# A change to a kernel

A Trainium2 kernel in raw Bass. Each change is traced through the code before it is run; then its result is given, and at the end why.

## The inputs

From the reference program:

~~~python
kernel_name = 'mk_gnn_preln_d4_gnn_r8_c9e156'
~~~

The reference program's inputs, by name, type and shape:

~~~text
x: float32 [6250, 64]
src: int32 [206250]
dst: int32 [206250]
edge_attr_8: float32 [206250, 8]
edge_type_16: int32 [206250]
edge_weight: float32 [206250]
L0_gnn_basis_msg_wt: float32 [64, 64, 16]
L0_gnn_basis_msg_bias: float32 [64, 16]
L0_gnn_basis_self_wt: float32 [64, 64, 16]
L0_gnn_basis_self_bias: float32 [64, 16]
L0_gnn_lin_comb: float32 [1, 16]
L1_gnn_weight: float32 [16, 64, 64]
L3_gnn_W_src: float32 [64, 64]
L3_gnn_b_src: float32 [64]
L3_gnn_W_tgt: float32 [64, 64]
L3_gnn_b_tgt: float32 [64]
L3_gnn_W_edge: float32 [64, 8]
L3_gnn_b_edge: float32 [64]
L3_gnn_W1: float32 [64, 192]
L3_gnn_b1: float32 [64]
L3_gnn_W2: float32 [32, 64]
L3_gnn_b2: float32 [32]
L3_gnn_W3: float32 [1, 32]
L3_gnn_b3: float32 [1]
~~~

## The kernel

This version passes the check below. Parts that the changes do not touch are left out, as marked.

~~~python
from contextlib import ExitStack
import concourse.bass as bass
from concourse import mybir
F32 = mybir.dt.float32
I32 = mybir.dt.int32
I16 = mybir.dt.int16
BF16 = mybir.dt.bfloat16
ALU = mybir.AluOpType
ACT = mybir.ActivationFunctionType
AX = mybir.AxisListType
P = 128
LN_EPS = 1e-5
L2_EPS = 1e-12
NEG_SLOPE = 0.01
G = 8
R = 4
def gnn_kernel(nc, x, src, dst, edge_attr, etype, eweight, msg_wt, msg_b, self_wt, self_b, lin, rel_w,
               W_src, b_src, W_tgt, b_tgt, W_edge, b_edge, W1, b1, W2, b2, W3, b3, out):
    N, D = x.shape
    E = src.shape[0]
    EA = edge_attr.shape[1]
    NREL = rel_w.shape[0]
    NBASE = msg_wt.shape[2]
    H2 = W2.shape[0]
    NODE_BLOCKS = -(-N // P)
    BG = 4
    NJ = -(-NODE_BLOCKS // BG)
    NB = NJ * BG
    NP = NB * P
    TILES = -(-E // P)
    assert NJ % 2 == 1 and NJ >= 5
    NC = -(-(TILES + NODE_BLOCKS - 1) // P)
    STEPS = NC * P
    assert STEPS % (G * R) == 0 and D == 64 and G * EA == 64 and H2 == 32
    NG = STEPS // G
    PAD_DST = NODE_BLOCKS * P - 1
    assert PAD_DST >= N
    DA = D + 1
    NH = 3
    assert NC % 2 == 1 and NC >= 5
    assert NB * P + P < 2 ** 15
    LN_SPLIT = 3 * BG
    RW1 = -(-(3 * P + 1) // 16) * 16
    RW = RW1 + EA * P
    QCOL = (3 + EA) * P
    EDGE = 2
    KP = 64
    KC = NODE_BLOCKS * P // KP
    COLS = KP * KC
    assert COLS == NODE_BLOCKS * P and KC <= P and P % 2 == 0
    NCH = -(-(TILES + PAD_DST + 1) // P)
    ITER = NC * P // (G * R)
    SUBS = P // G
    PER_TURN = (3, 2, 3, 2)
    BODY = 16
    PER_BODY = BODY * sum(PER_TURN) // SUBS
    BODIES = ITER // BODY
    TAIL = ITER - BODIES * BODY
    TAIL_TURN = 2
    BUILT0 = BODIES * PER_BODY + TAIL * R * TAIL_TURN // SUBS
    FIRST = (0, BUILT0)
    CHUNKS = (BUILT0, NCH - BUILT0)
    assert BODY * sum(PER_TURN) == PER_BODY * SUBS and PER_BODY % 2 == 0 and TAIL * R * TAIL_TURN % SUBS == 0
    assert BUILT0 % 2 == 0 and CHUNKS[1] == BODIES * PER_BODY and BODIES > 2 and TAIL >= 3 and NCH < KP
    QS = SUBS // R
    RW2 = 4 * P + 3
    HALF0 = -(-NODE_BLOCKS // 2)
    HALF1 = NODE_BLOCKS - HALF0
    BUFS = 4
    EVS = 8
    RS = 9
    GQ = -(-TILES // G)
    PER_SLOT = [len(range(r, GQ, R)) for r in range(R)]
    assert NODE_BLOCKS - 1 <= (RS - 3) * G and GQ % (RS * R) >= R and GQ * G <= STEPS
    with ExitStack() as ctx:
        def sb(name, shape, dt=F32):
            return ctx.enter_context(nc.sbuf_tensor(name, shape, dt))
        def sem(name):
            return ctx.enter_context(nc.semaphore(name))
        def dram(name, shape, dt=F32):
            return nc.dram_tensor(name, shape, dt).ap()
# ... lines 82 to 91 left out
        X = sb("X", [P, NB * D])
        H = sb("H", [P, NB * DA])
        pair = sb("pair", [P, 2, NB * D])
        TMP = pair[:, 0, :]
        AG = pair[:, 1, :]
        Xv = X[:].rearrange("p (b f) -> p b f", f=D)
# ... lines 98 to 100 left out
        ET = TMP[:, 0:HALF0 * P]
# ... lines 102 to 113 left out
        def part(words):
            used[0] += words
            assert used[0] <= BUFS * COLS
            return arena[:, used[0] - words:used[0]]
        ring = part(max(RS * G * D, R * G * 2 * D))
        gat = ring[:, 0:R * G * 2 * D].rearrange("p (r f) -> p r f", r=R)
        S_flat = part(2 * G * P)
        S = S_flat.rearrange("p (h k n) -> p h k n", h=2, k=G)
        ST0 = used[0]
        ST_flat = part(2 * G * P)
        ST = ST_flat[:, 0:G * P].bitcast(BF16).rearrange("p (h k n) -> p h k n", h=2, k=G)
        TO = part(BG * NREL * D)
# ... lines 126 to 132 left out
        T3 = arena[:, t3_0:t3_0 + t3_words].bitcast(BF16).rearrange("p (x f) -> p x f", x=3)
# ... lines 134 to 142 left out
        HS = part(2 * BG * DA).rearrange("p (h f) -> p h f", h=2)
        HT = part(2 * BG * P).rearrange("p (h f) -> p h f", h=2)
# ... lines 145 to 177 left out
        WR = sb("WR", [2 * D, NREL * D])
# ... lines 179 to 221 left out
        stage0 = ev[:].rearrange("p u f -> p (u f)")[:, 0:BG * D]
        ZW = EA * P // 2
        zeros = pc_flat[:, STEPS + D * NBASE:STEPS + D * NBASE + 688].bitcast(I32)
        ps = [ctx.enter_context(nc.psum_tensor(f"ps{i}", [P, 512], F32)) for i in range(8)]
        SEMS = """
# ... lines 227 to 229 left out
            half_ps half_mv proj_mv nrm_in nrm_out idx_ok pc_ok rec2_out beg_oh beg_ps off_in off_ps tile_in tile_ps iota_ok
            tix_ok row_d recs_in oh_ok q_ps q_ok recT cols_ok ohp_ok lhs_ok bmm bev l1_done emb_ok emb_out hop_mm sum_ok ev_a ev_d
            hop_T ag_a ag_d
            mm_ok S_ok acc_ok esc_ok ST_ok t3_ok ones_ok tb_ok pre_ps low1_ok h1_ok h2_ps h2_sum low2_ok h2_ok e_ps ge_ok
            acc_done rows_ps pass_ok out_in
            """.split()
        sems = {n: sem(n) for n in SEMS}
# ... lines 237 to 240 left out
        rows_in = [sem(f"rows_in{r}") for r in range(R)]
        attr_in = [sem(f"attr_in{r}") for r in range(R)]
        tab_out = [sem(f"tab_out{h}") for h in range(2)]
        def has_nodes(j, b):
            return not isinstance(j, int) or j * BG + b < NODE_BLOCKS
        def blocks_done(j, b):
            return BG - b if not has_nodes(j, b + 1) else 1
# ... lines 248 to 251 left out
        s_ = sems
        FULL = E // STEPS
        REST = E - FULL * STEPS
        NFULL = N // P
        NREST = N - NFULL * P
        TF = E // P
        EREST = (E - TF * P) * EA
        assert 0 < EREST and STEPS - TF - 1 <= P
        RC, RJ = REST // P, REST % P
        EVEN = FULL // 16 * 16
        assert 0 < RC < NC and RJ > 0 and 0 < EVEN < FULL
        def load_edges(eng, view, a, semaphore):
            for p0, p1 in ((0, EVEN), (EVEN, FULL)):
                eng.dma_start(view[p0:p1], a[p0 * STEPS:p1 * STEPS].rearrange("(p c j) -> p c j", c=NC, j=P)).then_inc(semaphore, 16)
            last = a[FULL * STEPS:E]
            eng.dma_start(view[FULL:FULL + 1, 0:RC, :], last[0:RC * P].rearrange("(p c j) -> p c j", p=1, j=P)).then_inc(semaphore, 16)
            eng.dma_start(view[FULL:FULL + 1, RC, 0:RJ], last[RC * P:REST].rearrange("(p j) -> p j", p=1)).then_inc(semaphore, 16)
        FLAT = [[(f, c) for c in range(c0, c0 + 4)] for f in range(2) for c0 in range(0, NC - 1, 4)] + [[(0, NC - 1), (1, NC - 1)]]
        assert NC % 4 == 1 and len(FLAT) <= 7
        def wait(eng, semaphore, value):
            if not isinstance(value, int) or value > 0:
                eng.wait_ge(semaphore, value)
        def turns(eng, n, body):
            body(0)
            with eng.Fori(1, n - 1) as i:
                body(i)
            body(n - 1)
        def message_turns(n, eng, body):
            def place(c0, o):
                return c0 + (FIRST[n] + o // SUBS), o % SUBS, (FIRST[n] + o // SUBS) % 2
            def whole(b):
                for k in range(BODY):
                    at = [k * sum(PER_TURN) + sum(PER_TURN[:r]) for r in range(R)]
                    body(b * BODY + k, [[place(b * PER_BODY, at[r] + t) for t in range(PER_TURN[r])] for r in range(R)])
            whole(0)
            with eng.Fori(1, BODIES) as b:
                whole(b)
            for k in range(TAIL):
                row = TAIL_TURN if n == 0 else 0
                body(BODIES * BODY + k, [[place(BODIES * PER_BODY, (k * R + r) * row + t) for t in range(row)] for r in range(R)])
        def next_chunk(row, pos):
            for c, at, h in row:
                if at == pos:
                    return c + 1, 1 - h
            return None
        def column_turns(eng, body):
            body(0, 0)
            with eng.Fori(0, (NC - 3) // 2) as i:
                for h in range(2):
                    body(i * 2 + (h + 1), 1 - h)
            body(NC - 2, 1)
            body(NC - 1, 0)
        @block.sync
        def _(sp):
# ... lines 306 to 341 left out
            sp.dma_start(rec2_d.rearrange("(p c) j -> p c j", c=NC), rec2f).then_inc(s_["rec2_out"], 16)
            def tables(n, tab, width):
                hb = BG // 2
                def group(j):
                    for h in range(2):
                        sp.wait_ge(s_["proj_mv"], (n * NJ + j) * BG + (h + 1) * hb)
                        if not isinstance(j, int):
                            sp.sem_inc(s_["turns_begun"], 1)
                        sp.dma_start(tab.rearrange("(p b) f -> p b f", p=P)[:, bass.ds(j * BG + h * hb, hb), :],
                                     (stage0 if n == 0 else TO)[:, h * hb * width:(h + 1) * hb * width].rearrange("p (b f) -> p b f", f=width)).then_inc(tab_out[h], 16)
                turns(sp, NJ, group)
            tables(0, tab0, D)
            def column_out(c, h):
                sp.wait_ge(s_["stair_f"], c + 1)
                sp.dma_start(rel_d[bass.ds(c * P, P), :], fld16[h]).then_inc(stair_o[h], 16)
                sp.wait_ge(s_["stair_e"], c + 1)
                sp.dma_start(attr_s[bass.ds(c * (P // G), P // G), :, :, :].rearrange("g q (t a) e -> (g q t) (a e)", t=2), eo[h]).then_inc(attr_o[h], 16)
# ... lines 359 to 367 left out
            def matrix_rows(c):
                wait(sp, s_["recT"], c)
                sp.reg_load([t0_reg], t0R[0:1, bass.ds(c, 1)])
                t0 = sp.snap(t0_reg, min_val=0, max_val=STEPS - P)
                sp.dma_start(recs, rec2_d[bass.ds(t0, P), :]).then_inc(s_["recs_in"], 16)
# ... lines 373 to 375 left out
            def matrix_out(n):
                def quarters(c):
                    matrix_rows(c + 1)
                    for r in range(R):
                        sp.wait_ge(s_["bev"], c * SUBS + (r + 1) * QS)
                        if not isinstance(c, int):
                            sp.sem_inc(s_["turns_begun"], 1)
                        rows = P // R * COLS
                        sp.dma_start(B_d[bass.ds(c * (P * COLS) + r * rows, rows)].rearrange("(i q x) -> q i x", q=P, x=KC),
                                     stg[:, r % 2, :].rearrange("p (i x) -> p i x", x=KC)).then_inc(b_out[r % 2], 16)
                with sp.Fori(FIRST[n], FIRST[n] + CHUNKS[n]) as c:
                    quarters(c)
            matrix_out(0)
            tables(1, tab1, NREL * D)
            matrix_out(1)
            for h in range(2):
                sp.wait_ge(tab_out[h], 32 * NJ)
                sp.wait_ge(b_out[h], NCH * 2 * 16)
            sp.wait_ge(s_["l1_done"], 1)
            for m in range(NH):
                for c in range(NCH):
                    u = m * NCH + c
                    wait(sp, s_["hop_mm"], u - BUFS + 1)
                    sp.dma_start(Bb[:, u % BUFS, :], B_d[c * P * COLS:(c + 1) * P * COLS].rearrange("(p x) -> p x", p=P)).then_inc(b_in[u % BUFS], 16)
            tables(2, tab3, 2 * D)
            sp.wait_ge(s_["proj_mv"], 3 * NJ * BG)
            def edge_rows(i):
                for r in range(R):
                    g = i * R + r
                    wait(sp, s_["ST_ok"], g - R + 1)
                    sp.dma_start(raw[:, r, :], rel_d[bass.ds(g * G, G), :].rearrange("(u k) e -> u (k e)", u=1)
                                 .to_broadcast([P, G * P])).then_inc(rows_in[r], 16)
                    if isinstance(g, int) and g == 0:
                        sp.wait_ge(s_["ones_ok"], 1)
                    wait(sp, s_["pre_ps"], g - R + 1)
                    sp.dma_start(attrT[0:2 * EA, r, :].rearrange("p (q e) -> p q e", e=P), attr_s[bass.ds(g, 1), :, :, :].rearrange("g q m e -> m (g q) e")).then_inc(attr_in[r], 16)
            for h in range(2):
                sp.wait_ge(tab_out[h], 48 * NJ)
            turns(sp, NG // R, edge_rows)
            sp.wait_ge(s_["pass_ok"], -(-NODE_BLOCKS // 8))
            sp.dma_start(out[0:NFULL * P, :].rearrange("(b p) f -> p b f", p=P), Xv[:, 0:NFULL, :]).then_inc(s_["out_in"], 16)
            sp.dma_start(out[NFULL * P:N, :], Xv[0:NREST, NFULL, :]).then_inc(s_["out_in"], 16)
            sp.wait_ge(s_["out_in"], 32)
        @block.gpsimd
        def _(pool):
            pool.iota(iotaI[:], [[1, P]], base=0, channel_multiplier=0).then_inc(s_["pool_const"], 1)
            pool.iota(iotaPi[:], [[0, 1]], base=0, channel_multiplier=1).then_inc(s_["pool_const"], 1)
            pool.memset(ident[:], 0.0).then_inc(s_["pool_const"], 1)
            pool.memset(lower[:], 1.0).then_inc(s_["pool_const"], 1)
            pool.wait_ge(s_["pool_const"], 4)
            pool.affine_select(out=ident[:], in_=ident[:], compare_op=ALU.not_equal, fill=1.0, base=0,
                               pattern=[[-1, P]], channel_multiplier=1).then_inc(s_["pool_const"], 1)
            pool.affine_select(out=lower[:], in_=lower[:], compare_op=ALU.is_gt, fill=0.0, base=0,
                               pattern=[[1, P]], channel_multiplier=-1).then_inc(s_["pool_const"], 1)
            pool.iota(tile_i[:], [[P, NC]], base=0, channel_multiplier=1).then_inc(s_["pool_const"], 1)
            pool.iota(stepVi[:], [[P, NCH + 1]], base=0, channel_multiplier=1).then_inc(s_["pool_const"], 1)
            pool.wait_ge(s_["rec_out"], 16 * 7)
            def records(c, h):
                pool.wait_ge(s_["tcol_ok"], c + 1)
                if not isinstance(c, int):
                    pool.sem_inc(s_["gathers_begun"], 1)
                pool.indirect_dma_start(rec_buf[h][:, 0:RW].bitcast(I32), None, rec_d,
                                        bass.IndirectOffsetOnAxis(ap=tcol[:, h:h + 1], axis=0)).then_inc(stair_g[h], 16)
            column_turns(pool, records)
            def gathers(n, table):
                def group(q, k):
                    pool.wait_ge(s_["idx_ok"], q + (n * GQ + 1))
                    if not isinstance(q, int):
                        pool.sem_inc(s_["gathers_begun"], 1)
                    for u in range(G):
                        at = (k % RS * G + u) * D
                        pool.indirect_dma_start(ring[:, at:at + D], None, table,
                                                bass.IndirectOffsetOnAxis(ap=idx[:, k % R, u:u + 1], axis=0)).then_inc(gather_ok[k % R], 16)
                size = RS * R
                with pool.Fori(0, GQ // size) as b:
                    for k in range(size):
                        group(b * size + k, k)
                for k in range(GQ % size):
                    group(GQ // size * size + k, k)
            for h in range(2):
                pool.wait_ge(tab_out[h], 16 * NJ)
            pool.wait_ge(s_["rec2_out"], 16)
            gathers(0, tab0)
            for h in range(2):
                pool.wait_ge(tab_out[h], 32 * NJ)
            gathers(1, tab1.rearrange("n (r f) -> (n r) f", f=D))
            for m in range(NH):
                pool.wait_ge(s_["emb_out"], 16 * (m + 1))
                for c in range(NCH):
                    u = m * NCH + c
                    wait(pool, s_["hop_mm"], u - EVS + 1)
                    pool.indirect_dma_start(ev[:, u % EVS, :], None, emb_d,
                                            bass.IndirectOffsetOnAxis(ap=dvI[:, c:c + 1], axis=0)).then_inc(ev_in[u % EVS], 16)
            for h in range(2):
                pool.wait_ge(tab_out[h], 48 * NJ)
            with pool.Fori(0, NG // R) as i:
                for r in range(R):
                    pool.wait_ge(s_["idx_ok"], i * R + (EDGE * GQ + r + 1))
                    pool.sem_inc(s_["gathers_begun"], 1)
                    for k in range(G):
                        pool.indirect_dma_start(gat[:, r, k * 2 * D:(k + 1) * 2 * D], None, tab3,
                                                bass.IndirectOffsetOnAxis(ap=idx[:, r, k:k + 1], axis=0)).then_inc(gather_ok[r], 16)
        @block.scalar
        def _(act):
            parts = [0]
            def std(blk0, blk1):
                parts[0] += 1
                act.wait_ge(s_["ln_var"], parts[0])
                act.activation(s3[:, blk0:blk1], s2[:, blk0:blk1], ACT.Sqrt).then_inc(s_["ln_std"], 1)
            def lengths(part, blk0, blk1):
                act.wait_ge(s_["nrm_in"], part)
                act.activation(s3[:, blk0:blk1], s2[:, blk0:blk1], ACT.Sqrt).then_inc(s_["nrm_out"], 1)
# ... lines 488 to 505 left out
            act.copy(b1w[:], ps[3][0:1, P:2 * P]).then_inc(s_["mlp_c"], 1)
            act.copy(We[:], ps[3][0:EA, D:2 * D]).then_inc(s_["mlp_c"], 1)
            def turn(n, ln_parts):
                def stage(j, q):
                    wait(act, s_["hT_ps"], n * NJ + j - 1)
                    if n == 1:
                        act.copy(HS[:, q, 0:BG * D].rearrange("p (b f) -> p b f", b=BG), Hv[:, bass.ds(j * BG, BG), :]).then_inc(s_["hs_ok"], 1)
                    else:
                        act.copy(HS[:, q, :], H[:, bass.ds(j * (BG * DA), BG * DA)]).then_inc(s_["hs_ok"], 1)
                def stationary(j, q):
                    act.wait_ge(s_["hT_ps"], n * NJ + j + 1)
                    wait(act, s_["proj_ps"], (n * NJ + j - 1) * BG)
                    if n == 1:
                        act.copy(HT[:, q, 0:BG * D], ps[q][:, 0:BG * D]).then_inc(s_["ht_ok"], 1)
                    else:
                        act.copy(HT[0:DA, q, :], ps[q][0:DA, :]).then_inc(s_["ht_ok"], 1)
                def move_pair(j, u):
                    if n != 1 or has_nodes(j, 2 * u):
                        wait(act, tab_out[u], (n * NJ + j) * 16)
                    if n == 1:
                        pair_of = [b for b in (2 * u, 2 * u + 1) if has_nodes(j, b)]
                        if not pair_of:
                            return
                        for w in range(2):
                            if w == 0:
                                act.wait_ge(s_["half_ps"], j * 2 + (u + 1))
                            else:
                                act.wait_ge(s_["proj_ps"], (n * NJ + j) * BG + 2 * u + 2)
                            for b in pair_of:
                                ins = act.copy(TO[:, b * NREL * D + w * 512:b * NREL * D + (w + 1) * 512], ps[2 + 2 * (b % 2) + w][:])
                            if w == 0:
                                ins.then_inc(s_["half_mv"], 1)
                        ins.then_inc(s_["proj_mv"], sum(blocks_done(j, b) for b in pair_of))
                        return
                    act.wait_ge(s_["proj_ps"], (n * NJ + j) * BG + 2 * u + 2)
                    two = ps[2 + u][:, 0:2 * width].rearrange("p (b f) -> p b f", b=2)
                    cols = bass.ds(j * (BG * D) + 2 * u * D, 2 * D)
                    tw = width // 2
                    act.copy((stage0 if n == 0 else TO)[:, 2 * u * tw:2 * (u + 1) * tw].rearrange("p (b f) -> p b f", b=2), two[:, :, 0:tw])
                    if n == 0:
                        ins = act.copy(AG[:, cols].rearrange("p (b f) -> p b f", b=2), two[:, :, tw:2 * tw])
                    else:
                        for t in range(2):
                            ins = act.copy(pair[:, t, cols].rearrange("p (b f) -> p b f", b=2), two[:, :, tw + t * D:tw + (t + 1) * D])
                    ins.then_inc(s_["proj_mv"], 2)
                def move(j):
                    move_pair(j, 0)
                    move_pair(j, 1)
                width = (2 * D, NREL * D, 4 * D)[n]
                act.wait_ge(s_["ln_ok"], ln_parts - 1)
                stage(0, 0)
                stage(1, 1)
                stationary(0, 0)
                stationary(1, 1)
                stage(2, 0)
                move_pair(0, 0)
                if n == 1:
                    lengths(2, LN_SPLIT, NB)
                elif n == 2:
                    std(LN_SPLIT, NB)
                move_pair(0, 1)
                stationary(2, 0)
                if n == 1:
                    move_pair(1, 0)
                    std(LN_SPLIT, NB)
                act.wait_ge(s_["ln_ok"], ln_parts)
                stage(3, 1)
                if n != 1:
                    move_pair(1, 0)
                move_pair(1, 1)
                stationary(3, 1)
                stage(4, 0)
                move(2)
                with act.Fori(1, (NJ - 3) // 2) as i:
                    for h in range(2):
                        stationary(i * 2 + (h + 2), h)
                        stage(i * 2 + (h + 3), 1 - h)
                        move(i * 2 + (h + 1))
                stationary(NJ - 1, 0)
                move(NJ - 2)
                move(NJ - 1)
            def columns_of(c, h):
                act.wait_ge(s_["recT"], c + 1)
                wait(act, s_["bmm"], (c - 1) * SUBS)
                act.copy(cols[:, h, :], ps[1][:]).then_inc(s_["cols_ok"], 1)
            def matrix_part(c, pos):
                act.wait_ge(s_["bmm"], c * SUBS + (pos + 1))
                r, j = pos // QS, pos % QS
                if j == 0:
                    wait(act, b_out[r % 2], c * 32 + r // 2 * 16)
                w = G // 2 * KC
                act.copy(stg[:, r % 2, j * w:(j + 1) * w], ps[3 + j % 2][:, 0:w]).then_inc(s_["bev"], 1)
            def message_pass(n, table):
                for r in range(R - 1):
                    act.wait_ge(s_["mm_ok"], n * NG + R)
                    act.copy(idx[:, r, :], table[:, r * G:(r + 1) * G]).then_inc(s_["idx_ok"], 1)
                def groups(i, parts):
                    for r in range(R):
                        if not (isinstance(i, int) and i * R + r + R - 1 >= GQ):
                            slot = (r + R - 1) % R
                            act.wait_ge(s_["mm_ok"], i * R + (n * NG + R + r + 1))
                            act.copy(idx[:, slot, :], table[:, bass.ds((i * R + (R - 1 + r)) * G, G)]).then_inc(s_["idx_ok"], 1)
                        for c, pos, h in parts[r]:
                            matrix_part(c, pos)
                        ahead = next_chunk(parts[r], 9)
                        if ahead:
                            columns_of(*ahead)
                message_turns(n, act, groups)
            def iota_bank():
                act.copy(ps[0][:, 0:P], iotaN[:]).then_inc(s_["iota_ok"], 1)
# ... lines 616 to 618 left out
            def attributes(c, h):
                act.wait_ge(stair_g[h], (c + 2 - h) * 8)
                act.wait_ge(attr_o[h], c * 8 + (16 - 8 * h))
                act.copy(eo[h].rearrange("p (a e) -> p a e", a=EA),
                         rec_buf[h][:, 0:EA * P].rearrange("p (e a) -> p a e", a=EA)).then_inc(s_["stair_e"], 1)
# ... lines 624 to 636 left out
            for m in range(NH):
# ... lines 638 to 644 left out
                for q in range(0, 7, 2):
                    act.wait_ge(s_["hop_T"], m * 7 + q + 1)
                    if q < 6:
                        act.copy(AGh[:, 4 * q:4 * q + 4, :, :], ps[(q - 1) % 8][:].rearrange("p (b h f) -> p b h f", b=4, h=2)).then_inc(s_["ag_a"], 1)
                    else:
                        act.copy(AG[:, 4 * q * D:(4 * q + 1) * D], ps[(q - 1) % 8][:, 0:D]).then_inc(s_["ag_a"], 1)
            std(0, LN_SPLIT)
            turn(2, 7)
            for r in range(R):
                act.wait_ge(s_["mm_ok"], EDGE * NG + r + 1)
                act.copy(idx[:, r, :], srcT[:, r * G:(r + 1) * G]).then_inc(s_["idx_ok"], 1)
            act.copy(ps[5][:, 0:P], iotaN[:]).then_inc(s_["iota_ok"], 1)
            regs = [act.alloc_register(f"act_blk{k}") for k in range(G)]
            for h in range(2):
                act.wait_ge(tab_out[h], 48 * NJ)
            act.wait_ge(s_["t3_ok"], 1)
            def target_rows(g, h):
                act.reg_load(regs, blkR[0:1, bass.ds(g * G, G)])
                blk_cols = [act.snap(x_, min_val=0, max_val=(NODE_BLOCKS - 1) * D) for x_ in regs]
                wait(act, s_["pre_ps"], g - 1)
                for k in range(G):
                    ins = act.copy(tb[:, h, k, :, :], T3[:, :, bass.ds(blk_cols[k], D)])
                ins.then_inc(s_["tb_ok"], 1)
            def first_units(g, h):
                act.wait_ge(s_["pre_ps"], g + 1)
                wait(act, s_["h1_ok"], g)
                act.activation(low1, ps[h][:], ACT.Copy, scale=NEG_SLOPE).then_inc(s_["low1_ok"], 1)
            def edges(i):
                for r in range(R):
# ... lines 674 to 695 left out
            pe.sem_inc(s_["mm_ok"], R)
# ... lines 697 to 726 left out
                def turn(j, q):
                    pe.wait_ge(s_["hs_ok"], n * NJ + j + 1)
                    wait(pe, s_["ht_ok"], n * NJ + j - 1)
                    for b in range(BG if n != 1 else BG // 2):
                        if n == 1:
                            ins = pe.transpose(ps[q][:, b * P:(b + 1) * P], HS[:, q, b * P:(b + 1) * P], ident[:])
                        else:
                            ins = pe.transpose(ps[q][0:DA, b * P:(b + 1) * P], HS[:, q, b * DA:(b + 1) * DA], ident[:])
                    ins.then_inc(s_["hT_ps"], 1)
# ... lines 736 to 772 left out
            def record_nodes(c):
                pe.wait_ge(s_["oh_ok"], c + 1)
                wait(pe, s_["cols_ok"], c)
                pe.matmul(ps[1][:, 0:1], rec_oh, recs[:, 4 * P + 2:4 * P + 3], start=True, stop=True).then_inc(s_["q_ps"], 1)
            def record_columns(c):
                pe.wait_ge(s_["q_ok"], c + 1)
                for f in range(4):
                    ins = pe.matmul(ps[1][:, f * P:(f + 1) * P], recs[:, f * P:(f + 1) * P], rec_oh, start=True, stop=True)
                ins.then_inc(s_["recT"], 1)
            def matrix_part(c, j):
                pe.wait_ge(s_["lhs_ok"], c * SUBS + (j + 1))
                wait(pe, s_["bev"], c * SUBS + (j - 1))
                for t in range(G):
                    a, i2 = t % 2, t // 2
                    ins = pe.matmul(ps[3 + j % 2][a * KP:(a + 1) * KP, i2 * KC:(i2 + 1) * KC], Lw[:, j % 2, t, :], Rc[:, j % 2, t, :],
                                    start=True, stop=True)
                ins.then_inc(s_["bmm"], 1)
# ... lines 790 to 817 left out
            def columns(c, h):
                pe.wait_ge(s_["stair_f"], c + 1)
                for f in range(2):
                    pe.transpose(ps[4][:, f * P:(f + 1) * P], fld[:, f * P:(f + 1) * P], ident[:])
                for f in range(2):
                    ins = pe.matmul(ps[4][0:1, (2 + f) * P:(3 + f) * P], blkw[:, f:f + 1], ident[:], start=True, stop=True)
                ins.then_inc(s_["stair_T"], 1)
# ... lines 825 to 880 left out
            def second_layer(g, h):
                pe.wait_ge(s_["h1_ok"], g + 1)
                half = G * D // 2
                for u in range(2):
                    ins = pe.matmul(ps[3][u * 2 * H2:(u + 1) * 2 * H2, 0:half], W2t[:], h1[:, h, u * half:(u + 1) * half], start=True, stop=True)
                ins.then_inc(s_["h2_ps"], 1)
            def third_layer(g, h):
                pe.wait_ge(s_["h2_ok"], g + 1)
                wait(pe, s_["esc_ok"], g)
                for u in range(2):
                    ins = pe.matmul(ps[4][:, u * 4:(u + 1) * 4], h2[:, h, u * P:(u + 1) * P], W3t[:], start=True, stop=True)
                ins.then_inc(s_["e_ps"], 1)
            def segment_edges(g, r):
                h = r % 2
                pe.wait_ge(s_["ge_ok"], g + 1)
                pe.wait_ge(s_["S_ok"], g + (EDGE * NG + 1))
                pe.wait_ge(s_["acc_ok"], (EDGE * NG + g - 1) * G)
                for k in range(G):
                    q, t = k // 2, k % 2
                    ins = pe.matmul(ps[6 + h][t * D:(t + 1) * D, q * P:(q + 1) * P], gv[:, r, k, 0:D], S[:, h, k, :], start=True, stop=True)
                ins.then_inc(s_["mm_ok"], 1)
            def edges(i):
                for r in range(R):
                    g = i * R + r
                    second_layer(g, r % 2)
                    if not (isinstance(g, int) and g == NG - 1):
                        first_layer(g + 1, i if r < R - 1 else i + 1, (r + 1) % R)
                    third_layer(g, r % 2)
                    if not (isinstance(g, int) and g == 0):
                        segment_edges(g - 1, (r - 1) % R)
# ... lines 911 to 921 left out
        def _(dve):
            steps = [0]
            def chain(ins):
                steps[0] += 1
                ins.then_inc(s_["dve"], 1)
                dve.wait_ge(s_["dve"], steps[0])
# ... lines 928 to 994 left out
            def layernorm(blk0, blk1):
                parts[0] += 1
                xb, hb, tb = Xv[:, blk0:blk1], Hv[:, blk0:blk1], TMPv[:, blk0:blk1]
                t1, t2, t3 = s1[:, blk0:blk1], s2[:, blk0:blk1], s3[:, blk0:blk1]
                per_row = t1.rearrange("p (b u) -> p b u", u=1).to_broadcast([P, blk1 - blk0, D])
                chain(dve.tensor_reduce(t1, xb, AX.X, ALU.add))
                chain(dve.tensor_scalar(t1, t1, 1.0 / D, None, ALU.mult))
                chain(dve.tensor_tensor(hb, xb, per_row, ALU.subtract))
                chain(dve.tensor_tensor(tb, hb, hb, ALU.mult))
                chain(dve.tensor_reduce(t2, tb, AX.X, ALU.add))
                chain(dve.tensor_scalar(t2, t2, 1.0 / D, LN_EPS, ALU.mult, ALU.add))
                dve.sem_inc(s_["ln_var"], 1)
                dve.wait_ge(s_["ln_std"], parts[0])
                chain(dve.reciprocal(t1, t3))
                chain(dve.scalar_tensor_tensor(hb, hb, 0.0, per_row, ALU.max, ALU.mult))
                dve.sem_inc(s_["ln_ok"], 1)
# ... lines 1011 to 1054 left out
            def tiles_of(c, h):
                dve.tensor_copy(tcol[:, h:h + 1], tile_i[:, bass.ds(c, 1)]).then_inc(s_["tcol_ok"], 1)
# ... lines 1057 to 1086 left out
            def steps_of(t, g, width=P):
                return t[:, bass.ds(g * G, G)].rearrange("p (k u) -> p k u", u=1).to_broadcast([P, G, width])
            def iota_view(n, w):
                bank = ps[5] if n == EDGE else ps[0]
                return bank[:, 0:w].rearrange("p (u n) -> p u n", u=1).to_broadcast([P, G, w])
            def one_hot(n, g, h):
                wait(dve, s_["mm_ok"], n * NG + g + (R - 1))
                dve.tensor_tensor(S[:, h, :, :], steps_of(relT, g), iota_view(n, P), ALU.is_equal).then_inc(s_["S_ok"], 1)
            regs = [dve.alloc_register(f"dve_blk{k}") for k in range(G)]
            def accumulate(n, i, r, acc):
                dve.reg_load(regs, blkR[0:1, bass.ds(i * (R * G) + r * G, G)])
                cols = [dve.snap(x_, min_val=0, max_val=(NODE_BLOCKS - 1) * D) for x_ in regs]
                dve.wait_ge(s_["mm_ok"], i * R + (n * NG + r + R + 1))
                for k in range(G):
                    if not (isinstance(i, int) and n == 0 and (i * R + r) * G + k < 2):
                        dve.wait_ge(s_["acc_ok"], i * (R * G) + ((n * NG + r) * G + k - 1))
                    a = (acc, TMP)[k % 2][:, bass.ds(cols[k], D)]
                    dve.tensor_tensor(a, a, ps[6 + r % 2][:, k * D:(k + 1) * D], ALU.add).then_inc(s_["acc_ok"], 1)
            def record_ends(c):
                dve.wait_ge(s_["recs_in"], c * 16 + 16)
                dve.tensor_scalar(ends[:], recs[:, 4 * P:4 * P + 2], c128[:, bass.ds(c, 1)], None, ALU.subtract).then_inc(s_["row_d"], 1)
                dve.wait_ge(s_["row_d"], c * 4 + 1)
                dve.tensor_scalar(begun_oh, iotaN[:], ends[:, 0:1], None, ALU.is_ge).then_inc(s_["row_d"], 1)
                dve.wait_ge(s_["row_d"], c * 4 + 2)
                dve.scalar_tensor_tensor(rec_oh, iotaN[:], ends[:, 1:2], begun_oh, ALU.is_lt, ALU.mult).then_inc(s_["oh_ok"], 1)
            def record_nodes(c):
                dve.wait_ge(s_["q_ps"], c + 1)
                dve.tensor_tensor(dcolAll[:, bass.ds(c, 1)], ps[1][:, 0:1], stepV[:, bass.ds(c, 1)], ALU.add).then_inc(s_["q_ok"], 1)
            def record_weights(c, h):
                dve.wait_ge(s_["cols_ok"], c + 1)
                d2, w = cols[:, h, 2 * P:3 * P], cols[:, h, 3 * P:4 * P]
                dve.scalar_tensor_tensor(d2, d2, c128[:, bass.ds(c, 1)], iotaN[:], ALU.subtract, ALU.is_equal).then_inc(s_["row_d"], 1)
                dve.wait_ge(s_["row_d"], c * 4 + 3)
                dve.tensor_tensor(d2, d2, w, ALU.mult).then_inc(s_["row_d"], 1)
            def matrix_part(c, h, j):
                def column(f, w):
                    s0 = f * P + j * G
                    return cols[:, h, s0:s0 + G].rearrange("p (k u) -> p k u", u=1).to_broadcast([P, G, w])
# ... lines 1125 to 1185 left out
            for m in range(NH):
# ... lines 1187 to 1190 left out
                dve.sem_inc(s_["sum_ok"], 1)
                dve.wait_ge(s_["hop_mm"], (m + 1) * NCH)
                for k in range(1, 7, 2):
                    dve.tensor_copy(ET[:, k * 512:(k + 1) * 512], ps[k][:]).then_inc(s_["ev_d"], 1)
# ... lines 1195 to 1200 left out
            for blk0, blk1 in ((0, LN_SPLIT), (LN_SPLIT, NB)):
                chain(dve.scalar_tensor_tensor(Xv[:, blk0:blk1], AGv[:, blk0:blk1], 0.25, Xv[:, blk0:blk1], ALU.mult, ALU.add))
                layernorm(blk0, blk1)
            dve.wait_ge(s_["proj_mv"], 3 * NJ * BG)
            chain(dve.tensor_copy(T3[:, 0, :], AG))
            chain(dve.tensor_tensor(AG, AG, T3[:, 0, :], ALU.subtract))
            chain(dve.tensor_copy(T3[:, 1, :], AG))
            chain(dve.tensor_tensor(AG, AG, T3[:, 1, :], ALU.subtract))
            chain(dve.tensor_copy(T3[:, 2, :], AG))
            dve.sem_inc(s_["t3_ok"], 1)
            chain(dve.tensor_tensor(X[:], X[:], TMP, ALU.add))
            chain(dve.memset(pair[:], 0.0))
            chain(dve.memset(attrT, 1.0))
            dve.sem_inc(s_["ones_ok"], 1)
            def spreader(g, i, r):
                dve.wait_ge(rows_in[r], (i + 1) * 16)
                wait(dve, s_["pre_ps"], g - 1)
                dve.tensor_scalar(ST[:, r % 2, :, :].rearrange("p k e -> p (k e)"), raw[:, r, :], iotaP[:, 0:1], None,
                                  ALU.is_equal).then_inc(s_["ST_ok"], 1)
            def first_units(g, h):
                dve.wait_ge(s_["low1_ok"], g + 1)
                wait(dve, s_["h2_ps"], g - 1)
                dve.tensor_tensor(h1[:, h, :], ps[h][:], low1, ALU.max).then_inc(s_["h1_ok"], 1)
            def second_units(g, h):
                dve.wait_ge(s_["low2_ok"], g + 1)
                wait(dve, s_["e_ps"], g - 1)
                dve.tensor_tensor(h2[:, h, :], ps[2][:, 0:G * D // 2], low2, ALU.max).then_inc(s_["h2_ok"], 1)
            def scale(g, r):
                xs = gat[:, r, :].rearrange("p (k f) -> p k f", f=2 * D)[:, :, 0:D]
                esc = ps[5][:, 2 * P:2 * P + G]
                dve.wait_ge(s_["e_ps"], g + 1)
                dve.tensor_scalar(esc.rearrange("p (a b t) -> p b a t", a=2, b=2), ps[4][:, 0:G].rearrange("p (b a t) -> p b a t", a=2, b=2),
                                  b3c[:, 0:1], 0.0, ALU.add, ALU.max).then_inc(s_["esc_ok"], 1)
                dve.wait_ge(s_["esc_ok"], g + 1)
                dve.tensor_tensor(xs, xs, esc.rearrange("p (k u) -> p k u", u=1).to_broadcast([P, G, D]), ALU.mult).then_inc(s_["ge_ok"], 1)
            def collect(g, r):
                dve.reg_load(regs, blkR[0:1, bass.ds(g * G, G)])
                blk_cols = [dve.snap(x_, min_val=0, max_val=(NODE_BLOCKS - 1) * D) for x_ in regs]
                dve.wait_ge(s_["mm_ok"], g + (EDGE * NG + R + 1))
                for k in range(G):
                    q, t = k // 2, k % 2
                    dve.wait_ge(s_["acc_ok"], g * G + (EDGE * NG * G + k - 1))
                    a = pair[t * D:(t + 1) * D, :, bass.ds(blk_cols[k], D)]
                    part = ps[6 + r % 2][t * D:(t + 1) * D, q * P:(q + 1) * P].rearrange("p (n e) -> p n e", n=2)
                    dve.tensor_tensor(a, a, part, ALU.add).then_inc(s_["acc_ok"], 1)
            def edges(i):
                for r in range(R):
                    g = i * R + r
                    if not (isinstance(g, int) and g < 2):
                        collect(g - 2, (r - 2) % R)
                    second_units(g, r % 2)
                    one_hot(EDGE, g, r % 2)
                    if not (isinstance(g, int) and g >= NG - 2):
                        spreader(g + 2, i if r < R - 2 else i + 1, (r + 2) % R)
                    if not (isinstance(g, int) and g == NG - 1):
                        first_units(g + 1, (r + 1) % 2)
                    scale(g, r)
# ... lines 1258 to 1271 left out
_INS = ['x', 'src', 'dst', 'edge_attr_8', 'edge_type_16', 'edge_weight', 'L0_gnn_basis_msg_wt', 'L0_gnn_basis_msg_bias',
# ... lines 1273 to 1275 left out
def kernel(**inputs):
# ... lines 1277 to 1282 left out
    for name in _INS:
        a = _np.ascontiguousarray(inputs[name])
        arrays[f"in_{name}_dram"] = a
        args.append(nc.dram_tensor(f"in_{name}_dram", a.shape, _mybir.dt.from_np(a.dtype), kind="ExternalInput").ap())
    o = nc.dram_tensor("out_0_dram", inputs['x'].shape, _mybir.dt.float32, kind="ExternalOutput").ap()
# ... lines 1288 to 1291 left out
~~~

## The check

Each version is built for the chip and then run in the instruction-level simulator with its race detector on. The run must end, and the outputs must be finite and agree with the reference within bounds. A version can fail by a data race, a semaphore race, a deadlock, NaN or inf, wrong values, a read of memory that it has not written, or a refusal by the build. The simulator fills memory that was never written with NaN and refuses most reads of bytes that still belong to an earlier tile. The race detector takes semaphore waits and drains, with what follows from them, as order. Queue order serves between TensorE's matmuls and transposes, except in the row-tile case below; on another engine it does not order a compute instruction's write after an earlier compute instruction's read, whatever the distance. It also counts as data races, when nothing orders them, two engines on one PSUM bank and 32-partition quadrant, reads included; two matmuls from different row tiles of one tiling mode into one bank and quadrant; and two Pool instructions in which different Q7 cores both read or both write the same 16 partitions, the cores being counted from each operand's start partition. A wait on an engine's compute instruction covers its earlier compute instructions. Most reads of SBUF or PSUM bytes last written under another tensor's name are refused, padding included.

## Change 1, to the kernel above

~~~diff
--- before.py
+++ after.py
@@ -51,17 +51,15 @@
     NCH = -(-(TILES + PAD_DST + 1) // P)
     ITER = NC * P // (G * R)
     SUBS = P // G
-    PER_TURN = (3, 2, 3, 2)
-    BODY = 16
-    PER_BODY = BODY * sum(PER_TURN) // SUBS
-    BODIES = ITER // BODY
-    TAIL = ITER - BODIES * BODY
-    TAIL_TURN = 2
-    BUILT0 = BODIES * PER_BODY + TAIL * R * TAIL_TURN // SUBS
+    BODY = 3
+    PER_TURN = (3, 3, 2) * R
+    PER_BODY = sum(PER_TURN) // SUBS
+    BODIES = (16, 15)
+    CHUNKS = tuple(n * PER_BODY for n in BODIES)
+    BUILT0 = CHUNKS[0]
     FIRST = (0, BUILT0)
-    CHUNKS = (BUILT0, NCH - BUILT0)
-    assert BODY * sum(PER_TURN) == PER_BODY * SUBS and PER_BODY % 2 == 0 and TAIL * R * TAIL_TURN % SUBS == 0
-    assert BUILT0 % 2 == 0 and CHUNKS[1] == BODIES * PER_BODY and BODIES > 2 and TAIL >= 3 and NCH < KP
+    assert len(PER_TURN) == BODY * R and PER_BODY * SUBS == sum(PER_TURN) and PER_BODY % 2 == 0
+    assert sum(CHUNKS) == NCH and NCH < KP and all(ITER - n * BODY >= 3 for n in BODIES)
     QS = SUBS // R
     RW2 = 4 * P + 3
     HALF0 = -(-NODE_BLOCKS // 2)
@@ -230,7 +228,7 @@
             half_ps half_mv proj_mv nrm_in nrm_out idx_ok pc_ok rec2_out beg_oh beg_ps off_in off_ps tile_in tile_ps iota_ok
             tix_ok row_d recs_in oh_ok q_ps q_ok recT cols_ok ohp_ok lhs_ok bmm bev l1_done emb_ok emb_out hop_mm sum_ok ev_a ev_d
             hop_T ag_a ag_d
-            mm_ok S_ok acc_ok esc_ok ST_ok t3_ok ones_ok tb_ok pre_ps low1_ok h1_ok h2_ps h2_sum low2_ok h2_ok e_ps ge_ok
+            mm_ok S_ok acc_ok esc_ok ST_ok t3_ok split_ok ones_ok tb_ok pre_ps low1_ok h1_ok h2_ps h2_sum low2_ok h2_ok e_ps ge_ok
             acc_done rows_ps pass_ok out_in
             """.split()
         sems = {n: sem(n) for n in SEMS}
@@ -241,6 +239,8 @@
         rows_in = [sem(f"rows_in{r}") for r in range(R)]
         attr_in = [sem(f"attr_in{r}") for r in range(R)]
         tab_out = [sem(f"tab_out{h}") for h in range(2)]
+        tab_odd = [sem(f"tab_odd{h}") for h in range(2)]
+        T_EVEN = (NJ, NJ + NJ // 2 + 1, 2 * NJ + NJ // 2 + 1)
         def has_nodes(j, b):
             return not isinstance(j, int) or j * BG + b < NODE_BLOCKS
         def blocks_done(j, b):
@@ -259,6 +259,7 @@
         assert 0 < EREST and STEPS - TF - 1 <= P
         RC, RJ = REST // P, REST % P
         EVEN = FULL // 16 * 16
+        assert NFULL % 16 == 0
         assert 0 < RC < NC and RJ > 0 and 0 < EVEN < FULL
         def load_edges(eng, view, a, semaphore):
             for p0, p1 in ((0, EVEN), (EVEN, FULL)):
@@ -277,23 +278,25 @@
                 body(i)
             body(n - 1)
         def message_turns(n, eng, body):
-            def place(c0, o):
-                return c0 + (FIRST[n] + o // SUBS), o % SUBS, (FIRST[n] + o // SUBS) % 2
             def whole(b):
+                rows, o = [], 0
+                for count in PER_TURN:
+                    rows.append([(b * PER_BODY + (FIRST[n] + (o + t) // SUBS), (o + t) % SUBS, (o + t) // SUBS % 2) for t in range(count)])
+                    o += count
                 for k in range(BODY):
-                    at = [k * sum(PER_TURN) + sum(PER_TURN[:r]) for r in range(R)]
-                    body(b * BODY + k, [[place(b * PER_BODY, at[r] + t) for t in range(PER_TURN[r])] for r in range(R)])
+                    body(b * BODY + k, rows[k * R:(k + 1) * R])
             whole(0)
-            with eng.Fori(1, BODIES) as b:
+            with eng.Fori(1, BODIES[n]) as b:
                 whole(b)
-            for k in range(TAIL):
-                row = TAIL_TURN if n == 0 else 0
-                body(BODIES * BODY + k, [[place(BODIES * PER_BODY, (k * R + r) * row + t) for t in range(row)] for r in range(R)])
+            for i in range(BODIES[n] * BODY, ITER):
+                body(i, [[] for r in range(R)])
         def next_chunk(row, pos):
             for c, at, h in row:
                 if at == pos:
                     return c + 1, 1 - h
             return None
+        def staging(n, odd):
+            return stage0 if n == 0 else ring[:, 0:BG * NREL * D] if n == 1 and odd else TO
         def column_turns(eng, body):
             body(0, 0)
             with eng.Fori(0, (NC - 3) // 2) as i:
@@ -342,14 +345,19 @@
             sp.dma_start(rec2_d.rearrange("(p c) j -> p c j", c=NC), rec2f).then_inc(s_["rec2_out"], 16)
             def tables(n, tab, width):
                 hb = BG // 2
-                def group(j):
+                def group(j, odd):
                     for h in range(2):
                         sp.wait_ge(s_["proj_mv"], (n * NJ + j) * BG + (h + 1) * hb)
                         if not isinstance(j, int):
                             sp.sem_inc(s_["turns_begun"], 1)
                         sp.dma_start(tab.rearrange("(p b) f -> p b f", p=P)[:, bass.ds(j * BG + h * hb, hb), :],
-                                     (stage0 if n == 0 else TO)[:, h * hb * width:(h + 1) * hb * width].rearrange("p (b f) -> p b f", f=width)).then_inc(tab_out[h], 16)
-                turns(sp, NJ, group)
+                                     staging(n, odd)[:, h * hb * width:(h + 1) * hb * width].rearrange("p (b f) -> p b f", f=width)).then_inc((tab_odd if n == 1 and odd else tab_out)[h], 16)
+                group(0, 0)
+                with sp.Fori(0, (NJ - 3) // 2) as i:
+                    for odd in (1, 0):
+                        group(i * 2 + (2 - odd), odd)
+                group(NJ - 2, 1)
+                group(NJ - 1, 0)
             tables(0, tab0, D)
             def column_out(c, h):
                 sp.wait_ge(s_["stair_f"], c + 1)
@@ -389,7 +397,8 @@
             tables(1, tab1, NREL * D)
             matrix_out(1)
             for h in range(2):
-                sp.wait_ge(tab_out[h], 32 * NJ)
+                sp.wait_ge(tab_out[h], 16 * T_EVEN[1])
+                sp.wait_ge(tab_odd[h], 16 * (NJ // 2))
                 sp.wait_ge(b_out[h], NCH * 2 * 16)
             sp.wait_ge(s_["l1_done"], 1)
             for m in range(NH):
@@ -410,12 +419,14 @@
                     wait(sp, s_["pre_ps"], g - R + 1)
                     sp.dma_start(attrT[0:2 * EA, r, :].rearrange("p (q e) -> p q e", e=P), attr_s[bass.ds(g, 1), :, :, :].rearrange("g q m e -> m (g q) e")).then_inc(attr_in[r], 16)
             for h in range(2):
-                sp.wait_ge(tab_out[h], 48 * NJ)
+                sp.wait_ge(tab_out[h], 16 * T_EVEN[2])
             turns(sp, NG // R, edge_rows)
+            for b in range(0, NFULL, 16):
+                sp.wait_ge(s_["pass_ok"], b // 8 + 2)
+                sp.dma_start(out[b * P:(b + 16) * P, :].rearrange("(b p) f -> p b f", p=P), Xv[:, b:b + 16, :]).then_inc(s_["out_in"], 16)
             sp.wait_ge(s_["pass_ok"], -(-NODE_BLOCKS // 8))
-            sp.dma_start(out[0:NFULL * P, :].rearrange("(b p) f -> p b f", p=P), Xv[:, 0:NFULL, :]).then_inc(s_["out_in"], 16)
             sp.dma_start(out[NFULL * P:N, :], Xv[0:NREST, NFULL, :]).then_inc(s_["out_in"], 16)
-            sp.wait_ge(s_["out_in"], 32)
+            sp.wait_ge(s_["out_in"], 16 * (NFULL // 16 + 1))
         @block.gpsimd
         def _(pool):
             pool.iota(iotaI[:], [[1, P]], base=0, channel_multiplier=0).then_inc(s_["pool_const"], 1)
@@ -457,7 +468,8 @@
             pool.wait_ge(s_["rec2_out"], 16)
             gathers(0, tab0)
             for h in range(2):
-                pool.wait_ge(tab_out[h], 32 * NJ)
+                pool.wait_ge(tab_out[h], 16 * T_EVEN[1])
+                pool.wait_ge(tab_odd[h], 16 * (NJ // 2))
             gathers(1, tab1.rearrange("n (r f) -> (n r) f", f=D))
             for m in range(NH):
                 pool.wait_ge(s_["emb_out"], 16 * (m + 1))
@@ -467,7 +479,7 @@
                     pool.indirect_dma_start(ev[:, u % EVS, :], None, emb_d,
                                             bass.IndirectOffsetOnAxis(ap=dvI[:, c:c + 1], axis=0)).then_inc(ev_in[u % EVS], 16)
             for h in range(2):
-                pool.wait_ge(tab_out[h], 48 * NJ)
+                pool.wait_ge(tab_out[h], 16 * T_EVEN[2])
             with pool.Fori(0, NG // R) as i:
                 for r in range(R):
                     pool.wait_ge(s_["idx_ok"], i * R + (EDGE * GQ + r + 1))
@@ -519,9 +531,12 @@
                         act.copy(HT[:, q, 0:BG * D], ps[q][:, 0:BG * D]).then_inc(s_["ht_ok"], 1)
                     else:
                         act.copy(HT[0:DA, q, :], ps[q][0:DA, :]).then_inc(s_["ht_ok"], 1)
-                def move_pair(j, u):
+                def move_pair(j, u, odd):
                     if n != 1 or has_nodes(j, 2 * u):
-                        wait(act, tab_out[u], (n * NJ + j) * 16)
+                        if n == 1:
+                            wait(act, (tab_odd if odd else tab_out)[u], j * 8 + (-8 if odd else T_EVEN[0] * 16))
+                        else:
+                            wait(act, tab_out[u], j * 16 + (0 if n == 0 else T_EVEN[1] * 16))
                     if n == 1:
                         pair_of = [b for b in (2 * u, 2 * u + 1) if has_nodes(j, b)]
                         if not pair_of:
@@ -532,7 +547,7 @@
                             else:
                                 act.wait_ge(s_["proj_ps"], (n * NJ + j) * BG + 2 * u + 2)
                             for b in pair_of:
-                                ins = act.copy(TO[:, b * NREL * D + w * 512:b * NREL * D + (w + 1) * 512], ps[2 + 2 * (b % 2) + w][:])
+                                ins = act.copy(staging(n, odd)[:, b * NREL * D + w * 512:b * NREL * D + (w + 1) * 512], ps[2 + 2 * (b % 2) + w][:])
                             if w == 0:
                                 ins.then_inc(s_["half_mv"], 1)
                         ins.then_inc(s_["proj_mv"], sum(blocks_done(j, b) for b in pair_of))
@@ -541,16 +556,16 @@
                     two = ps[2 + u][:, 0:2 * width].rearrange("p (b f) -> p b f", b=2)
                     cols = bass.ds(j * (BG * D) + 2 * u * D, 2 * D)
                     tw = width // 2
-                    act.copy((stage0 if n == 0 else TO)[:, 2 * u * tw:2 * (u + 1) * tw].rearrange("p (b f) -> p b f", b=2), two[:, :, 0:tw])
+                    act.copy(staging(n, odd)[:, 2 * u * tw:2 * (u + 1) * tw].rearrange("p (b f) -> p b f", b=2), two[:, :, 0:tw])
                     if n == 0:
                         ins = act.copy(AG[:, cols].rearrange("p (b f) -> p b f", b=2), two[:, :, tw:2 * tw])
                     else:
                         for t in range(2):
                             ins = act.copy(pair[:, t, cols].rearrange("p (b f) -> p b f", b=2), two[:, :, tw + t * D:tw + (t + 1) * D])
                     ins.then_inc(s_["proj_mv"], 2)
-                def move(j):
-                    move_pair(j, 0)
-                    move_pair(j, 1)
+                def move(j, odd):
+                    move_pair(j, 0, odd)
+                    move_pair(j, 1, odd)
                 width = (2 * D, NREL * D, 4 * D)[n]
                 act.wait_ge(s_["ln_ok"], ln_parts - 1)
                 stage(0, 0)
@@ -558,32 +573,32 @@
                 stationary(0, 0)
                 stationary(1, 1)
                 stage(2, 0)
-                move_pair(0, 0)
+                move_pair(0, 0, 0)
                 if n == 1:
                     lengths(2, LN_SPLIT, NB)
                 elif n == 2:
                     std(LN_SPLIT, NB)
-                move_pair(0, 1)
+                move_pair(0, 1, 0)
                 stationary(2, 0)
                 if n == 1:
-                    move_pair(1, 0)
+                    move_pair(1, 0, 1)
                     std(LN_SPLIT, NB)
                 act.wait_ge(s_["ln_ok"], ln_parts)
                 stage(3, 1)
                 if n != 1:
-                    move_pair(1, 0)
-                move_pair(1, 1)
+                    move_pair(1, 0, 1)
+                move_pair(1, 1, 1)
                 stationary(3, 1)
                 stage(4, 0)
-                move(2)
+                move(2, 0)
                 with act.Fori(1, (NJ - 3) // 2) as i:
                     for h in range(2):
                         stationary(i * 2 + (h + 2), h)
                         stage(i * 2 + (h + 3), 1 - h)
-                        move(i * 2 + (h + 1))
+                        move(i * 2 + (h + 1), 1 - h)
                 stationary(NJ - 1, 0)
-                move(NJ - 2)
-                move(NJ - 1)
+                move(NJ - 2, 1)
+                move(NJ - 1, 0)
             def columns_of(c, h):
                 act.wait_ge(s_["recT"], c + 1)
                 wait(act, s_["bmm"], (c - 1) * SUBS)
@@ -656,7 +671,7 @@
             act.copy(ps[5][:, 0:P], iotaN[:]).then_inc(s_["iota_ok"], 1)
             regs = [act.alloc_register(f"act_blk{k}") for k in range(G)]
             for h in range(2):
-                act.wait_ge(tab_out[h], 48 * NJ)
+                act.wait_ge(tab_out[h], 16 * T_EVEN[2])
             act.wait_ge(s_["t3_ok"], 1)
             def target_rows(g, h):
                 act.reg_load(regs, blkR[0:1, bass.ds(g * G, G)])
@@ -1201,15 +1216,26 @@
             for blk0, blk1 in ((0, LN_SPLIT), (LN_SPLIT, NB)):
                 chain(dve.scalar_tensor_tensor(Xv[:, blk0:blk1], AGv[:, blk0:blk1], 0.25, Xv[:, blk0:blk1], ALU.mult, ALU.add))
                 layernorm(blk0, blk1)
-            dve.wait_ge(s_["proj_mv"], 3 * NJ * BG)
-            chain(dve.tensor_copy(T3[:, 0, :], AG))
-            chain(dve.tensor_tensor(AG, AG, T3[:, 0, :], ALU.subtract))
-            chain(dve.tensor_copy(T3[:, 1, :], AG))
-            chain(dve.tensor_tensor(AG, AG, T3[:, 1, :], ALU.subtract))
-            chain(dve.tensor_copy(T3[:, 2, :], AG))
+            def split(j):
+                w = BG * D
+                here = slice(j * w, (j + 1) * w)
+                ag = AG[:, here]
+                dve.wait_ge(s_["proj_mv"], j * BG + (2 * NJ * BG + BG))
+                dve.tensor_copy(T3[:, 0, here], ag).then_inc(s_["split_ok"], 1)
+                dve.wait_ge(s_["split_ok"], j * 6 + 1)
+                dve.tensor_tensor(ag, ag, T3[:, 0, here], ALU.subtract).then_inc(s_["split_ok"], 1)
+                dve.wait_ge(s_["split_ok"], j * 6 + 2)
+                dve.tensor_copy(T3[:, 1, here], ag).then_inc(s_["split_ok"], 1)
+                dve.wait_ge(s_["split_ok"], j * 6 + 3)
+                dve.tensor_tensor(ag, ag, T3[:, 1, here], ALU.subtract).then_inc(s_["split_ok"], 1)
+                dve.wait_ge(s_["split_ok"], j * 6 + 4)
+                dve.tensor_copy(T3[:, 2, here], ag).then_inc(s_["split_ok"], 1)
+                dve.tensor_tensor(X[:, here], X[:, here], TMP[:, here], ALU.add).then_inc(s_["split_ok"], 1)
+                dve.wait_ge(s_["split_ok"], j * 6 + 6)
+                dve.memset(pair[:, :, here], 0.0)
+            for j in range(NJ):
+                split(j)
             dve.sem_inc(s_["t3_ok"], 1)
-            chain(dve.tensor_tensor(X[:], X[:], TMP, ALU.add))
-            chain(dve.memset(pair[:], 0.0))
             chain(dve.memset(attrT, 1.0))
             dve.sem_inc(s_["ones_ok"], 1)
             def spreader(g, i, r):
~~~

### Trace

1. The diff, in order.
 - Constants: `BODY`, `PER_TURN`, `PER_BODY`, `BODIES`, `CHUNKS`, `BUILT0` and the asserts; `TAIL` and `TAIL_TURN` go.
 - Semaphores: `split_ok`, `tab_odd[0..1]`; tuple `T_EVEN`; assert `NFULL % 16 == 0`.
 - `message_turns` is rewritten; `staging` puts odd turns of table 1 into `ring`.
 - `tables` on sync is unrolled by two, and the waits of sync, gpsimd and scalar on `tab_out` are recounted.
 - `move_pair` and `move` take `odd`.
 - The output DMA goes in 16-block pieces behind `pass_ok`.
 - The T3 split, the X add and the memset of `pair` go per four blocks.

2. Sizes. `for q in range(0, 7, 2)` moves 4 pairs with h=2 for q<6, which is 48 blocks, and one block for q=6. So NODE_BLOCKS=49, NJ=13, NB=52, NFULL=48. `NC % 4 == 1` with `len(FLAT) <= 7` gives NC<=13; the old `BODIES > 2` needs ITER=4*NC>=48; so NC=13, ITER=52, STEPS=1664, SUBS=16. The `w` copies fill 2*512 words per block, so NREL*D=1024. The assert 48 % 16 == 0 holds.

3. New constants. sum((3,3,2)*4)=32, so PER_BODY=2; CHUNKS=(32,30), total 62. The old code had 30+4*4*2/16=32 and 30, so NCH=62 and `sum(CHUNKS) == NCH` holds. len(PER_TURN)=12=3*4; ITER-48=4 and ITER-45=7, both >=3; 62<64. No assert fires.

4. `message_turns`, pass 0. whole(0) gives rows at positions 0-2, 3-5, 6-7, 8-10, 11-13, 14-15 for chunk 0, then the same six for chunk 1 with parity 1. At b=8: chunks 16 and 17, turns 24..26. At b=15: chunks 30 and 31, turns 45..47; empty turns 48..51 follow. Pass 1 starts at chunk 32 (even), b=14 ends at chunk 61, empty turns 45..51. `(o + t) // SUBS % 2` equals the chunk's parity, because FIRST and b*2 are even.

5. Does an earlier symbolic i or c break a wait that must be skipped? The first symbolic c is 2, where `c * 32 + r // 2 * 16` is 64 and `c * SUBS + (j - 1)` is 31, both positive. The special case in `accumulate`, `(i * R + r) * G + k < 2`, concerns i=0 only, still an int. The guard against GQ sees int i from 48 in pass 0, exactly as before, and from 45 in pass 1.

6. Could the new row grouping make a cross-engine cycle? In the old 3,2,3,2 pattern the starts advance by 5 per two rows modulo 16, so 3-rows and 2-rows began at every residue. Each of the six new rows is a grouping already met. With events acting at the end of the row that holds their position, separate and shared rows both occurred before. The hidden `groups` and `matrix_part` bodies may hold other position constants; the printed `next_chunk(parts[r], 9)` falls in row 8-10 once per chunk. Sync still issues four quarters per chunk, with `bev` at 4, 8, 12, 16 and `matrix_rows(c + 1)` before them. No cycle shows in the printed lines.

7. `tables` trips: j=0; then i=0..4 gives j=1,2 up to 9,10; then 11 and 12. All 13 appear with correct parity. In `move`, the Fori runs i=1..4 (NJ-3)//2=5 exclusive, with j=2i+1 odd and 2i+2 even; then 11 odd and 12 even. j=0,1,2 are passed as 0,1,0.

8. Counts. T_EVEN=(13,20,33). Table 1 sends even j seven times per half to `tab_out` (13+7=20, 320) and odd j six times to `tab_odd` (96). Waits 16*T_EVEN[1]=320 and 16*(13//2)=96 match; after table 2, 528=33*16.
 ACT waits: even j=2 needs 2*8+208=224, fourteen DMAs, so j=0 has landed; j=12 needs 304, nineteen, so j=10 has landed. Odd j=1 needs 0; j=3 needs 16; j=11 needs 80, five DMAs (1..9). Table 2 at j needs 320+16j, right.
 At j=12, u=1 has no nodes and ACT returns without waiting, so the DMAs of j=10 and j=12 for half 1 may be in flight on one semaphore. The later waits on it ask for the full 320, where both have landed, and the DRAM rows are disjoint. That half of TO was last written by j=10, so it is initialised.

9. `ring[:, 0:4096]` for odd turns. Ring holds max(4608, 4096)=4608 words, so it fits, and it is the same arena tensor as TO. The first write is ACT's `move_pair(1, 0, 1)`, with no tab wait. Who used ring before? `gathers(0, tab0)` writes it, pass 0 consumes it. `accumulate` waits `mm_ok` through the last group, and ACT waits `ln_ok`, raised by DVE after the layernorm of the accumulated result. The Trainium skill's PSUM page says an increment on the matmul fires at its completion, and matmuls complete in program order, so consumption by PE precedes ACT's write. The gather waits are hidden.
 Next writer: gathers(1), behind the 320 and 96 waits on gpsimd, thus behind every DMA read of ring. Sync also waits both before loading `Bb`.

10. `split(j)`: `proj_mv` at 104+4(j+1): 108 for j=0, 132 for j=6, 156 for j=12. ACT alone raises it, by 2 per pair in j order, and in table 1 j=12 adds `blocks_done`=4, so the base is 104. Both column slices of `pair` for j are then written. DVE increments per j: copy, subtract, copy, subtract, copy, add, six; waits at +1,+2,+3,+4,+6. Each subtract that overwrites `ag` follows the finished copy that read it. The memset waits +6, after the last reads of AG and TMP. Later ACT writes touch only later columns.

11. The skill's VectorE page warns that the drain does not protect a same-engine read after write. The memset of `pair` has no increment. `chain(dve.memset(attrT, 1.0))` comes after it and waits, and a wait on a compute instruction covers the engine's earlier compute instructions, so `collect` is ordered. `t3_ok` is a sequencer increment, but `split_ok` at 78 already covers the last T3 copy.

12. T3 is now written during turn(2). Does T3 share arena words with anything still live there? The TO slice of table 2 (512 words) is excluded by evidence: the old code wrote T3 after `proj_mv` only, not after `tab_out`, while sync could still read TO. HS and HT are different: the old full `proj_mv` wait covered PE's reads of them. They come from `part` after T3's definition; `t3_0` and intervening allocations are left out. No printed line makes them overlap, and none rules it out.

13. Output. `pass_ok` waits 2, 4, 6 for 16, 32, 48 blocks, then 7=ceil(49/8); four DMAs give 64=16*(3+1). The early pieces need `pass_ok` raised once per eight blocks in order; its producer is hidden, though the final count of 7 agrees with that. The slices end at block 48, inside Xv.

14. Weighing. All printed counts, slots and parities close. The riskiest new access is T3 written while turn(2) still runs, a possible race only if its hidden range covers HS or HT. The next is ring as a staging buffer, closed by `act.wait_ge(s_["ln_ok"], ln_parts - 1)` before it and the `tab_odd` wait after it. The forecast is a pass.

Verdict before the run: it passes the check (chance of passing: 77 in 100).

### Result

The version passed the check.

## Why change 1 passed

A near version failed with a data race:

~~~text
RaceCondition: Single-core race (core 0)
WRITE(pair) without proper synchronization with prior op READ(pair) which is DVE instruction #7518, but this WRITE is only synchronized with DVE instructions through #7517.
Prior Instruction I-28288 : DVE TensorCopy out=[dt.bfloat16@arena_set:R[DVE_tmp_28293][[50176, 128], [1, 256]]] in=[dt.float32@pair_set:R[DVE_tmp_28259][[6656, 128], [1, 256]]] 
Current Instruction I-28302 : DVE Memset out=[dt.float32@pair_set:R[DVE_tmp_28300][[6656, 128], [3328, 2], [1, 256]]] mode=Const constant=0 
~~~

From that version to this one:

~~~diff
--- before.py
+++ after.py
@@ -1219,19 +1219,20 @@
             def split(j):
                 w = BG * D
-                here = bass.ds(j * w, w)
+                here = slice(j * w, (j + 1) * w)
                 ag = AG[:, here]
                 dve.wait_ge(s_["proj_mv"], j * BG + (2 * NJ * BG + BG))
                 dve.tensor_copy(T3[:, 0, here], ag).then_inc(s_["split_ok"], 1)
-                dve.wait_ge(s_["split_ok"], j * 4 + 1)
+                dve.wait_ge(s_["split_ok"], j * 6 + 1)
                 dve.tensor_tensor(ag, ag, T3[:, 0, here], ALU.subtract).then_inc(s_["split_ok"], 1)
-                dve.wait_ge(s_["split_ok"], j * 4 + 2)
+                dve.wait_ge(s_["split_ok"], j * 6 + 2)
                 dve.tensor_copy(T3[:, 1, here], ag).then_inc(s_["split_ok"], 1)
-                dve.wait_ge(s_["split_ok"], j * 4 + 3)
+                dve.wait_ge(s_["split_ok"], j * 6 + 3)
                 dve.tensor_tensor(ag, ag, T3[:, 1, here], ALU.subtract).then_inc(s_["split_ok"], 1)
-                dve.wait_ge(s_["split_ok"], j * 4 + 4)
-                dve.tensor_copy(T3[:, 2, here], ag)
-                dve.tensor_tensor(X[:, here], X[:, here], TMP[:, here], ALU.add)
+                dve.wait_ge(s_["split_ok"], j * 6 + 4)
+                dve.tensor_copy(T3[:, 2, here], ag).then_inc(s_["split_ok"], 1)
+                dve.tensor_tensor(X[:, here], X[:, here], TMP[:, here], ALU.add).then_inc(s_["split_ok"], 1)
+                dve.wait_ge(s_["split_ok"], j * 6 + 6)
                 dve.memset(pair[:, :, here], 0.0)
-            with dve.Fori(0, NJ) as j:
+            for j in range(NJ):
                 split(j)
             dve.sem_inc(s_["t3_ok"], 1)
~~~

The riskiest place is the end of `split(j)`, where `dve.memset(pair[:, :, here], 0.0)` overwrites both `AG` and `TMP` columns. Just before it, `dve.tensor_copy(T3[:, 2, here], ag)` reads `AG`, and the X add reads `TMP`. This version gives both readers an increment of `split_ok`, six per `j`, and `dve.wait_ge(s_["split_ok"], j * 6 + 6)` precedes the memset. For `j=0` it waits for 6, for `j=12` for 78.

The near version stopped at `j * 4 + 4`, which covers only up to the second subtract. Its copy into `T3[:, 2]` and its add had no increment. The message says so: the memset writes `pair`, is "only synchronized with DVE instructions through #7517", and the prior read is #7518, a TensorCopy from `pair` to `arena`. The first two copies are covered by waits, so #7518 is the third copy. The add would be exposed likewise; no message names it.

The deciding rule is the check's: outside TensorE, queue order does not order a compute instruction's write after an earlier compute instruction's read. The Trainium skill calls the VectorE queue strict FIFO, and its page on the engine warns of a same-engine read after write, not of this order. What the near version does on a chip was not run.

The `proj_mv` wait, 108 for `j=0` and 156 for `j=12`, orders ACT's writes before the split.

The trace in hindsight. The forecast was right. Step 10 decided it: six increments, waits at +1, +2, +3, +4 and +6, and the memset behind the last reads of `AG` and `TMP`. That is the protection the near version lacked.

No conclusion of a step is false. Step 2 misreads one line on the way to its sizes: the quoted ACT loop over `range(0, 7, 2)` takes only q=0, 2 and 4 below 6, which is 24 blocks. The 48 blocks need the odd q as well, whose lines are left out. The message's `pair` row of 6656 = 2*52*64 words agrees with NB=52.

Step 12 left open whether `T3` shares words with `HS` or `HT`. The pass shows no race reported there in the simulated run, though the lines that place `T3` stay unprinted. Steps 6, 9 and 13 also rested partly on left-out lines: `groups` and VectorE's `matrix_part`, the gather waits, and the producer of `pass_ok`. The run met no deadlock, race or wrong value from them. None of this settles the chip.

To carry over. When a bulk clear on VectorE is cut into slices, check that the last VectorE compute instruction that reads the slice, or a later one, increments a semaphore and that the clear waits for it, or that an explicit drain stands before the clear, since the race detector takes no queue order there for a write after a read.
